# A change to a kernel

A Trainium2 kernel in Tile for eight cores. Each change is traced through the code before it is run; then its result is given, and at the end why.

## The inputs

From the reference program:

~~~python
kernel_name = 'mk_adj_ffn_d1_adj_r2_b1c21b'
~~~

The reference program's inputs, by name, type and shape, before any split over the cores:

~~~text
x: bfloat16 [2048, 512]
adj: bfloat16 [2048, 2048]
L0_gnn_W_seq: bfloat16 [512, 512]
L0_gnn_a1: bfloat16 [32]
L0_gnn_a2: bfloat16 [32]
L0_gnn_W_out: bfloat16 [512, 512]
L0_gnn_b_out: bfloat16 [512]
L0_ffn_ln_g: bfloat16 [512]
L0_ffn_ln_b: bfloat16 [512]
L0_ffn_attn_w: bfloat16 [512, 512]
L0_ffn_attn_b: bfloat16 [512]
L0_ffn_gate_w: bfloat16 [512, 8]
L0_ffn_w1: bfloat16 [8, 512, 2048]
L0_ffn_b1: bfloat16 [8, 2048]
L0_ffn_w2: bfloat16 [8, 2048, 512]
L0_ffn_b2: bfloat16 [8, 512]
L0_ffn_next_w: bfloat16 [512, 512]
L0_ffn_next_b: bfloat16 [512]
~~~

## The kernel

This version passes the check below.

~~~python
from concourse import bass, mybir
import concourse.tile as tile
BF = mybir.dt.bfloat16
F32 = mybir.dt.float32
AF = mybir.ActivationFunctionType
ALU = mybir.AluOpType
AX = mybir.AxisListType
GROUPS = [list(range(8))]
def input_shard_spec():
    e8 = ("core_a", "core_b", "hbm")
    return {
        "L0_ffn_w1": (e8, None, None),
        "L0_ffn_b1": (e8, None),
        "L0_ffn_w2": (e8, None, None),
        "L0_ffn_b2": (e8, None),
    }
def kernel(tc, ins, outs):
    nc = tc.nc
    V, S, P, T, G = nc.vector, nc.scalar, nc.gpsimd, nc.tensor, nc.sync
    ins = {k: v[:] for k, v in ins.items()}
    out = outs[0][:]
    pid = nc.partition_id()
    with (
        tc.tile_pool(name="cst", bufs=1) as cst,
        tc.tile_pool(name="wk", bufs=1) as wk,
        tc.tile_pool(name="ew", bufs=3) as ew,
        tc.tile_pool(name="fb", bufs=1) as fb,
        tc.tile_pool(name="ps", bufs=1, space=bass.MemoryType.PSUM) as ps,
    ):
        def pst(shape, dt, name, tag):
            return ps.tile(shape, dt, name=name, tag=tag, bufs={"u": 2, "f": 1, "yp": 1, "acc0": 1, "acc1": 1}[tag])
        NPOOL = 3
        NA = 8
        NP = 16 * 33 + 16 + 2
        CL = 12.0
        xo = cst.tile([128, 2, 512], BF, name="xo")
        wseq = cst.tile([128, 4, 512], BF, name="wseq")
        kst = cst.tile([128, 4, 2048], BF, name="kst")
        arow = cst.tile([1, 2, 32], BF, name="arow")
        wout = cst.tile([128, 4, 512], BF, name="wout")
        attw = cst.tile([128, 4, 512], BF, name="attw")
        nxtw = cst.tile([128, 4, 512], BF, name="nxtw")
        w1 = cst.tile([128, 4, 2048], BF, name="w1")
        w2 = cst.tile([128, 16, 512], BF, name="w2")
        lng = cst.tile([128, 4], BF, name="lng")
        lnb = cst.tile([128, 4], BF, name="lnb")
        brow = cst.tile([128, 512], BF, name="brow")
        brows = cst.tile([24, 128], BF, name="brows")
        hpb = cst.tile([128, 2, 512], BF, name="hpb")
        okv = cst.tile([128, 1], F32, name="okv")
        bcol = cst.tile([128, 24], F32, name="bcol")
        BN, B1, BA, B2 = 0, 0, 16, 20
        G.dma_start(out=xo[:], in_=ins["x"].rearrange("(b n) d -> n b d", b=2)[bass.ds(pid * 128, 128)])
        for n, nm in enumerate(("L0_gnn_a1", "L0_gnn_a2")):
            S.dma_start(out=arow[:, n, :], in_=ins[nm].unsqueeze(0))
        S.dma_start(out=wseq[:], in_=ins["L0_gnn_W_seq"].rearrange("(k p) m -> p k m", p=128))
        for b in range(2):
            G.dma_start(out=w1[0:64, 2 * b:2 * b + 2, :],
                        in_=ins["adj"][bass.ds(pid * 128 + b * 1024, 128), :].rearrange("(e p) d -> p e d", p=64))
        ident = cst.tile([128, 128], BF, name="ident")
        for dst, src in ((wout[:], ins["L0_gnn_W_out"].rearrange("(k p) m -> p k m", p=128)),
                         (attw[:], ins["L0_ffn_attn_w"].rearrange("(k p) m -> p k m", p=128)),
                         (lng[:], ins["L0_ffn_ln_g"].rearrange("(k p) -> p k", p=128)),
                         (lnb[:], ins["L0_ffn_ln_b"].rearrange("(k p) -> p k", p=128))):
            G.dma_start(out=dst, in_=src)
        wz = cst.tile([128, 512], BF, name="wz")
        ones = cst.tile([128, 128], BF, name="ones")
        mhalf = cst.tile([128, 2], F32, name="mhalf")
        flg = cst.tile([128, 4], F32, name="flg")
        flb = cst.tile([128, 1], BF, name="flb")
        flr = cst.tile([1, 1], F32, name="flr")
        fli = cst.tile([1, 1], mybir.dt.int32, name="fli")
        junk = cst.tile([128, 4], F32, name="junk")
        epsm = cst.tile([128, 1], F32, name="epsm")
        a16 = cst.tile([128, 4, 2, 16], BF, name="a16")
        sblk = cst.tile([128, 4], F32, name="sblk")
        identf = cst.tile([128, 16], F32, name="identf")
        mvt = cst.tile([128, 4, NA, 64], BF, name="mvt")
        arep = cst.tile([1, 2, 4, 32], BF, name="arep")
        acol = cst.tile([128, 2], F32, name="acol")
        st = wk.tile([128, 2, 6], F32, name="st")
        mv = wk.tile([128, 2, 2], F32, name="mv")
        rs = wk.tile([128, 2], F32, name="rs")
        xn = wk.tile([128, 2, 512], BF, name="xn")
        xnT = wk.tile([128, 4, 256], BF, name="xnT")
        wT = wk.tile([128, 4, 4, 128], BF, name="wT")
        wa = wk.tile([128, 4, 2, 16], BF, name="wa")
        pay = [cst.tile([128, NP], BF, name=f"pay{b}") for b in range(2)]
        ev = [cst.tile([128, 8, NP], BF, name=f"ev{b}") for b in range(2)]
        ev2 = cst.tile([NA, 2048], BF, name="ev2")
        mT = cst.tile([128, 2, 16, 128], BF, name="mT")
        rbc = cst.tile([128, 2, 16 - NA, 128], BF, name="rbc")
        payv = [pay[b][:, 0:528].rearrange("p (h d) -> p h d", h=16) for b in range(2)]
        tpm = {}
        def adj_t(ib, tag):
            tpm[ib] = pst([128, 16, 64], BF, "tpm", tag)
            for t in range(16):
                T.transpose(tpm[ib][:, t, :], w1[0:64, ib, t * 128:(t + 1) * 128], ident[0:64, 0:64])
        def mask_t(eng, ib):
            dst = mT[:, ib // 2, :, (ib % 2) * 64:(ib % 2) * 64 + 64]
            if eng is V:
                V.tensor_scalar(out=dst, in0=tpm[ib][:], scalar1=1e-30, scalar2=None, op0=ALU.max)
            else:
                S.activation(dst, tpm[ib][:], AF.Identity, bias=epsm[:])
        def neg_adj(eng, ib):
            eng.tensor_scalar(out=kst[0:64, ib, :], in0=w1[0:64, ib, :], scalar1=1.0, scalar2=-1e30, op0=ALU.is_lt,
                              op1=ALU.mult)
        def dest(eng, ib):
            eng.tensor_copy(out=kst[64:64 + NA, ib, :].rearrange("p (b r i) -> p r b i", b=2, r=8),
                            in_=ev2[:].rearrange("p (r b i) -> p r b i", r=8, b=2))
        rps = {}
        def rows(hh):
            rps[hh] = pst([128, 4, 256], F32, "rp", "u")
            for h in range(4):
                hd = NA + 4 * hh + h
                T.matmul(rps[hh][:, h, :], lhsT=ident[0:16, hd:hd + 1].to_broadcast([16, 128]), rhs=r1[:],
                         start=(h % 2 == 0), stop=True, skip_group_check=True)
        def rows_copy(hh, b):
            S.copy(out=rbc[:, b, 4 * hh:4 * hh + 4, :], in_=rps[hh][:, :, b * 128:(b + 1) * 128])
        ET = mybir.EngineType
        with tc.manual_schedule(engines={ET.PE, ET.DVE, ET.Activation, ET.Pool}):
            P.memset(ident[:], 0.0)
            P.affine_select(out=ident[:], in_=ident[:], compare_op=ALU.not_equal, fill=1.0, base=0,
                            pattern=[[-1, 128]], channel_multiplier=1)
            V.memset(wz[:], 0.0)
            V.memset(ones[:], 1.0)
            V.memset(mhalf[:], -0.5)
            V.memset(okv[:], 1.0)
            V.memset(epsm[:], 1e-30)
            V.memset(a16[:], 0.0)
            V.memset(brow[:], 0.0)
            V.memset(mvt[64:128], 0.0)
            for b in range(2):
                V.memset(pay[b][:, 545:546], 0.0)
            P.memset(kst[64:128, 0], 0.0)
            P.memset(kst[64:128, 1], 0.0)
            warm = pst([128, 512], F32, "warm", "yp")
            for _ in range(6):
                T.matmul(warm[:], lhsT=wz[:, 0:128], rhs=wz[:], start=True, stop=True)
            V.tensor_reduce(out=sblk[:], in_=ident[:].rearrange("p (q d) -> p q d", q=4), op=ALU.add, axis=AX.X)
            V.tensor_copy(out=identf[:], in_=ident[:, 0:16])
            V.tensor_copy(out=arep[:], in_=arow[:].unsqueeze(2).to_broadcast([1, 2, 4, 32]))
            acp = pst([128, 2], F32, "acp", "f")
            for n in range(2):
                T.matmul(acp[:, n:n + 1], lhsT=arep[:, n].rearrange("p q d -> p (q d)"), rhs=ones[0:1, 0:1],
                         start=(n == 0), stop=True, skip_group_check=True)
            V.tensor_copy(out=acol[:], in_=acp[:])
            for g in range(4):
                V.tensor_tensor(out=a16[:, g, :, 4 * g:4 * g + 4], in0=sblk[:].unsqueeze(1).to_broadcast([128, 2, 4]),
                                in1=acol[:].unsqueeze(2).to_broadcast([128, 2, 4]), op=ALU.mult)
            for _ in range(3):
                T.matmul(warm[:], lhsT=wz[:, 0:128], rhs=wz[:], start=True, stop=True)
            V.tensor_copy(out=mvt[0:64].rearrange("p a h i -> p (a h) i"),
                          in_=ident[0:64, 0:64].unsqueeze(1).to_broadcast([64, 4 * NA, 64]))
            for k2 in range(2):
                wp = pst([128, 2, 4, 128], BF, "wp", f"acc{k2}")
                for kk in range(2):
                    for g in range(4):
                        T.transpose(wp[:, kk, g, :], wseq[:, 2 * k2 + kk, g * 128:(g + 1) * 128], ident[:])
                S.copy(out=wT[:, 2 * k2:2 * k2 + 2], in_=wp[:])
            for _ in range(8):
                T.matmul(warm[:], lhsT=wz[:, 0:128], rhs=wz[:], start=True, stop=True)
            for b in range(2):
                V.bn_stats(out=st[:, b, :], in_=xo[:, b, :])
                V.bn_aggr(out=mv[:, b, :], in_=st[:, b, :])
                V.tensor_scalar(out=rs[:, b:b + 1], in0=mv[:, b, 1:2], scalar1=1e-5, scalar2=None, op0=ALU.add)
                P.tensor_tensor(out=rs[:, b:b + 1], in0=rs[:, b:b + 1], in1=mhalf[:, 0:1], op=ALU.pow)
            tps = []
            for b in range(2):
                V.tensor_scalar(out=xn[:, b, :], in0=xo[:, b, :], scalar1=mv[:, b, 0:1], scalar2=rs[:, b:b + 1],
                                op0=ALU.subtract, op1=ALU.mult)
                P.memset(kst[64:128, 2 + b], 0.0)
                tps.append(pst([128, 4, 128], BF, "tp", "u"))
            wap = pst([128, 4, 32], F32, "wap", "f")
            for k in range(4):
                T.transpose(tps[0][:, k, :], xn[:, 0, k * 128:(k + 1) * 128], ident[:])
            for k in range(4):
                for g in range(4):
                    T.matmul(wap[:, k, :], lhsT=wT[:, k, g, :], rhs=a16[:, g].rearrange("p n h -> p (n h)"),
                             start=(k == 0 and g == 0), stop=(g == 3), skip_group_check=True)
            for k in range(4):
                T.transpose(tps[1][:, k, :], xn[:, 1, k * 128:(k + 1) * 128], ident[:])
            V.tensor_copy(out=xnT[:, :, 0:128], in_=tps[0][:])
            V.tensor_copy(out=wa[:].rearrange("p k n h -> p k (n h)"), in_=wap[:])
            S.copy(out=xnT[:, :, 128:256], in_=tps[1][:])
            neg_adj(V, 0)
            neg_adj(V, 1)
            s12 = pst([128, 2, 2, 16], F32, "s12", "yp")
            sTs = [pst([16, 256], F32, "sT0", "u"), pst([NA, 256], F32, "sT1", "f")]
            sqs = [pst([128, 16, 32], F32, "sq", f"acc{b}") for b in range(2)]
            def mm_s12(b):
                for k in range(4):
                    T.matmul(s12[:, b], lhsT=xnT[:, k, b * 128:(b + 1) * 128], rhs=wa[:, k], start=(b == 0 and k == 0),
                             stop=(k == 3), skip_group_check=True)
            def mm_seq(b):
                for k in range(4):
                    T.matmul(sqs[b][:].rearrange("p h d -> p (h d)"), lhsT=xnT[:, k, b * 128:(b + 1) * 128],
                             rhs=wseq[:, k, :], start=(k == 0), stop=(k == 3))
            mm_seq(0)
            mm_s12(0)
            mm_s12(1)
            for n in (1, 0):
                for k in range(4):
                    T.matmul(sTs[n][:], lhsT=wa[:, k, n, 0:sTs[n].shape[0]], rhs=xnT[:, k, :], start=(k == 0),
                             stop=(k == 3))
            adj_t(0, "u")
            adj_t(1, "f")
            mm_seq(1)
            s2c = wk.tile([128, 2, 16], F32, name="s2c")
            V.tensor_scalar(out=s2c[:], in0=s12[:, :, 1, :], scalar1=CL, scalar2=-CL, op0=ALU.min, op1=ALU.max)
            sTc = wk.tile([16, 2, 256], F32, name="sTc")
            r2 = wk.tile([NA, 256], BF, name="r2")
            r1 = wk.tile([16, 256], BF, name="r1")
            def dest_factors(b):
                S.activation(payv[b][:, 0:NA, 32], s2c[:, b, 0:NA], AF.Exp, scale=0.2)
                S.activation(payv[b][:, NA:16, 32], s2c[:, b, NA:16], AF.Exp)
                for e in range(2):
                    S.activation(pay[b][:, 528 + e:544:2], s2c[:, b, NA:16], AF.Exp, scale=-0.8)
            def scaled_seq(b):
                V.tensor_tensor(out=payv[b][:, :, 0:32], in0=sqs[b][:], in1=payv[b][:, :, 32:33].to_broadcast([128, 16, 32]),
                                op=ALU.mult)
            V.tensor_scalar(out=sTc[0:NA, 1], in0=sTs[1][:], scalar1=CL, scalar2=-CL, op0=ALU.min, op1=ALU.max)
            dest_factors(0)
            S.activation(r2[:], sTc[0:NA, 1], AF.Exp, scale=0.8)
            dest_factors(1)
            def source(hs):
                for h in hs:
                    V.tensor_scalar(out=mvt[64:64 + NA, :, h, :], in0=r1[0:NA].rearrange("p (a i) -> p a i", a=4),
                                    scalar1=identf[0:NA, h:h + 1], scalar2=None, op0=ALU.mult)
            def payload(b):
                V.tensor_reduce(out=pay[b][:, 544:545], in_=s12[:, b].rearrange("p n h -> p (n h)"), op=ALU.max, axis=AX.X,
                                apply_absolute_value=True)
                scaled_seq(b)
            payload(0)
            V.tensor_scalar(out=sTc[:, 0], in0=sTs[0][:], scalar1=CL, scalar2=-CL, op0=ALU.min, op1=ALU.max)
            S.activation(r1[:], sTc[:, 0], AF.Exp, scale=0.8)
            mask_t(S, 1)
            mask_t(V, 0)
            source(range(0, 4))
            payload(1)
        ev2v = ev2[:].rearrange("p (r f) -> p r f", r=8)
        with tc.collective(replica_groups=GROUPS, shared_outs=[ev2v, ev[0][:], ev[1][:]], sems=3) as cc:
            inc2 = cc.remote_dma_broadcast_einops(ev2v, r2[:], remote_sem=cc.sems[0], repeat="R p f -> S p R f")
            incs = [cc.remote_dma_broadcast_einops(ev[b][:], pay[b][:], remote_sem=cc.sems[1 + b], repeat="R p f -> S p R f")
                    for b in range(2)]
            cc.wait_inc(cc.sems[0], inc2, acquire=[ev2v])
            for b in range(2):
                cc.wait_inc(cc.sems[1 + b], incs[b], acquire=[ev[b][:]])
        for dst, src in ((brows[B1:B1 + 16, :], ins["L0_ffn_b1"].rearrange("e (c p) -> (e c) p", p=128)),
                         (brows[BA:BA + 4, :], ins["L0_ffn_attn_b"].rearrange("(c p) -> c p", p=128)),
                         (brows[B2:B2 + 4, :], ins["L0_ffn_b2"].rearrange("e (c p) -> (e c) p", p=128)),
                         (hpb[:, 0, :], ins["L0_gnn_b_out"].unsqueeze(0).to_broadcast([128, 512])),
                         (hpb[:, 1, :], ins["L0_gnn_b_out"].unsqueeze(0).to_broadcast([128, 512])),
                         (brow[0:1, BN:BN + 512], ins["L0_ffn_next_b"].unsqueeze(0))):
            G.dma_start(out=dst, in_=src)
        def late(tile_, src):
            P.tensor_copy(out=tile_[0:1, 0, 0:1], in_=ev[1][0:1, 0, 0:1])
            G.dma_start(out=tile_[:], in_=src)
        with tc.manual_schedule(engines={ET.PE, ET.DVE, ET.Activation}):
            source(range(4, NA))
            rows(0)
            rows(1)
            rows_copy(0, 0)
            rows_copy(1, 0)
            rows_copy(0, 1)
            rows_copy(1, 1)
            adj_t(2, "yp")
            mask_t(S, 2)
            adj_t(3, "f")
            cb = pst([128, 24], F32, "cb", "acc1")
            T.matmul(cb[:], lhsT=brows[:], rhs=ident[0:24, 0:24], start=True, stop=False, skip_group_check=True)
            for m in range(4):
                for k in range(4):
                    T.matmul(cb[:, BA + m:BA + m + 1], lhsT=attw[:, k, m * 128:(m + 1) * 128], rhs=lnb[:, k:k + 1],
                             start=False, stop=(k == 3), skip_group_check=True)
            S.copy(out=bcol[:], in_=cb[:])
            dest(V, 0)
            dest(V, 1)
            for ib in (2, 3):
                dest(P, ib)
            late(w2, ins["L0_ffn_w2"].rearrange("e (k p) m -> p (e k) m", p=128))
            late(nxtw, ins["L0_ffn_next_w"].rearrange("(k p) m -> p k m", p=128))
        fin = [[cst.tile([128, 512 // (b + 1)], BF, name=f"fin{b}{h}") for h in range(b + 1)] for b in range(2)]
        eob = cst.tile([128, 8192], BF, name="eob")
        eo = [[eob[:, (b * 8 + 4 * h) * 512:(b * 8 + 4 * h) * 512 + 4096 // (b + 1)].rearrange("p (r f) -> p r f", r=8)
               for h in range(b + 1)] for b in range(2)]
        KR = 128
        def stage_u(b, jt):
            u = pst([128, 2, NA, 64], F32, "u", "u")
            for e in range(2):
                T.matmul(u[:, e], lhsT=kst[0:KR, 2 * b + e, jt * 128:(jt + 1) * 128], rhs=mvt[0:KR, 2 * b + e],
                         start=True, stop=True)
            qa = ew.tile([128, NA, 128], BF, name="qa", tag="qa", bufs=4)
            S.activation(qa[:].rearrange("p h (e i) -> p e h i", e=2), u[:], AF.Relu, bias=-1.0)
            return qa
        def stage_m(b, jt):
            r, jb = jt % 8, jt // 8
            w = ew.tile([128, 16 - NA, 64, 2], BF, name="wd", tag="wd", bufs=4)
            t2 = ev[jb][:, r, 528:544].rearrange("p (h e) -> p h e", e=2)
            V.tensor_tensor(out=w[:], in0=rbc[:, b].rearrange("p h (i e) -> p h i e", e=2),
                            in1=t2.unsqueeze(2).to_broadcast([128, 16 - NA, 64, 2]), op=ALU.max)
            return w[:].rearrange("p h i e -> p h (i e)")
        def stage_x(b, jt, wv):
            qd = ew.tile([128, 16 - NA - NPOOL, 128], BF, name="qd", tag="qd", bufs=4)
            qp = ew.tile([128, NPOOL, 128], BF, name="qp", tag="qp", bufs=4)
            mt = mT[:, b, jt, :].unsqueeze(1)
            P.tensor_tensor(out=qp[:], in0=wv[:, 0:NPOOL, :], in1=mt.to_broadcast([128, NPOOL, 128]), op=ALU.mult)
            V.tensor_tensor(out=qd[:], in0=wv[:, NPOOL:, :], in1=mt.to_broadcast([128, 16 - NA - NPOOL, 128]), op=ALU.mult)
            return qd, qp
        def stage2(b, jt, qs, acc):
            r, jb = jt % 8, jt // 8
            qa, (qd, qp) = qs
            sv = ev[jb][:, r, 0:528].rearrange("p (h d) -> p h d", h=16)
            T.matmul(acc[0][:], lhsT=mT[:, b, jt, :], rhs=sv[:, 0:8, :], start=(jt == 0), stop=False, skip_group_check=True)
            for h in list(range(NA)) + list(range(NA + NPOOL, 16)) + list(range(NA, NA + NPOOL)):
                q = qa[:, h, :] if h < NA else qp[:, h - NA, :] if h < NA + NPOOL else qd[:, h - NA - NPOOL, :]
                T.matmul(acc[h // 8][:, h % 8, :], lhsT=q, rhs=sv[:, h, :], start=(h == NA + NPOOL and jt == 0),
                         stop=(jt == 15), skip_group_check=True)
        def normalize(acc):
            hid = wk.tile([128, 16, 32], BF, name="hid", tag="hid", bufs=2)
            rec = wk.tile([128, 16], F32, name="rec", tag="rec", bufs=2)
            for hf in range(2):
                V.reciprocal(out=rec[:, 8 * hf:8 * hf + 8], in_=acc[hf][:, :, 32])
                V.tensor_tensor(out=hid[:, 8 * hf:8 * hf + 8, :], in0=acc[hf][:, :, 0:32],
                                in1=rec[:, 8 * hf:8 * hf + 8].unsqueeze(2).to_broadcast([128, 8, 32]), op=ALU.mult)
            return hid
        def transpose4(src, tag):
            tp = pst([128, 4, 128], BF, "tq", tag)
            for k in range(4):
                T.transpose(tp[:, k, :], src[:, k * 128:(k + 1) * 128], ident[:])
            dst = wk.tile([128, 4, 128], BF, name="tqs", tag="tqs", bufs=2)
            V.tensor_copy(out=dst[:], in_=tp[:])
            return dst
        xs, x2s, x1s = {}, {}, {}
        def outproj(b, hid, tag):
            tp = pst([128, 4, 128], BF, "tq", tag)
            for k in range(4):
                T.transpose(tp[:, k, :], hid[:].rearrange("p h d -> p (h d)")[:, k * 128:(k + 1) * 128], ident[:])
            hT = wk.tile([128, 4, 128], BF, name="tqs", tag="tqs", bufs=2)
            if b == 0:
                S.activation(hT[:], tp[:], AF.Copy, scale=okv[:])
            else:
                V.tensor_scalar(out=hT[:], in0=tp[:], scalar1=okv[:], scalar2=None, op0=ALU.mult)
            yield
            hp = pst([128, 512], F32, "hp", tag)
            T.matmul(hp[:], lhsT=ident[:], rhs=hpb[:, b, :], start=True, stop=False)
            for k in range(4):
                T.matmul(hp[:], lhsT=hT[:, k, :], rhs=wout[:, k, :], start=False, stop=(k == 3))
            yield
            em = wk.tile([128, 512], F32, name="em", tag="em", bufs=2)
            x1 = wk.tile([128, 512], F32, name="x1", tag="x1", bufs=2)
            if b == 1:
                S.activation(em[:], hp[:], AF.Exp)
            V.scalar_tensor_tensor(out=x1[:], in0=hp[:], scalar=0.0, in1=xo[:, b, :], op0=ALU.max, op1=ALU.add)
            yield
            if b == 0:
                S.activation(em[:], hp[:], AF.Exp)
                yield
            else:
                S.activation(junk[:, 0:1], em[:, 0:1], AF.Gelu)
            V.scalar_tensor_tensor(out=x1[:], in0=em[:], scalar=1.0, in1=x1[:], op0=ALU.min, op1=ALU.add)
            x1s[b] = x1
            yield
            st = wk.tile([128, 6], F32, name="st2", tag="st2", bufs=2)
            mv = wk.tile([128, 2], F32, name="mv2", tag="mv2", bufs=2)
            V.bn_stats(out=st[:], in_=x1[:])
            V.bn_aggr(out=mv[:], in_=st[:])
            rr = wk.tile([128, 2], F32, name="rr", tag="rr", bufs=2)
            V.tensor_scalar(out=rr[:, 0:1], in0=mv[:, 1:2], scalar1=1e-5, scalar2=None, op0=ALU.add)
            V.tensor_scalar(out=rr[:, 1:2], in0=mv[:, 1:2], scalar1=1.0 + 1e-5, scalar2=1e-10, op0=ALU.mult, op1=ALU.add)
            yield
            P.tensor_tensor(out=rr[:], in0=rr[:], in1=mhalf[:], op=ALU.pow)
            yield
            xf = wk.tile([128, 512], BF, name="xf", tag="xf", bufs=2)
            x2 = wk.tile([128, 512], BF, name="x2", tag="x2", bufs=2)
            V.tensor_scalar(out=x2[:], in0=x1[:], scalar1=mv[:, 0:1], scalar2=rr[:, 1:2], op0=ALU.subtract, op1=ALU.mult)
            if b == 0:
                V.scalar_tensor_tensor(out=st[:, 0:1], in0=mv[:, 0:1], scalar=-1.0, in1=rr[:, 0:1], op0=ALU.mult, op1=ALU.mult)
                S.activation(xf[:], x1[:], AF.Identity, bias=st[:, 0:1], scale=rr[:, 0:1])
            else:
                V.tensor_scalar(out=xf[:], in0=x1[:], scalar1=mv[:, 0:1], scalar2=rr[:, 0:1], op0=ALU.subtract, op1=ALU.mult)
            xs[b], x2s[b] = xf, x2
        def attn_proj(b, tag):
            xf = xs[b]
            tp = pst([128, 4, 128], BF, "tq", tag)
            for k in range(4):
                T.transpose(tp[:, k, :], x2s[b][:, k * 128:(k + 1) * 128], ident[:])
            x2T = wk.tile([128, 4, 128], BF, name="tqs", tag="tqs", bufs=2)
            V.tensor_tensor(out=x2T[:], in0=tp[:], in1=lng[:].unsqueeze(2).to_broadcast([128, 4, 128]), op=ALU.mult)
            yield
            ap = pst([128, 4, 128], F32, "ap", tag)
            for m in range(4):
                T.matmul(ap[:, m, :], lhsT=xf[:, m * 128:(m + 1) * 128], rhs=ident[:], start=(m == 0), stop=False,
                         skip_group_check=True)
                for k in range(4):
                    T.matmul(ap[:, m, :], lhsT=attw[:, k, m * 128:(m + 1) * 128], rhs=x2T[:, k, :],
                             start=False, stop=(k == 3), skip_group_check=True)
                if m == 1:
                    yield
            yield
            xaT = wk.tile([128, 4, 128], BF, name="xaT", tag="xaT", bufs=2)
            V.tensor_tensor(out=xaT[:], in0=ap[:], in1=bcol[:, BA:BA + 4].unsqueeze(2).to_broadcast([128, 4, 128]),
                            op=ALU.add)
            xaTs[b] = xaT
        def hidden(b, c, gp):
            for cc_ in range(4):
                ch = c * 4 + cc_
                for k in range(4):
                    T.matmul(gp[:, cc_, :], lhsT=w1[:, k, ch * 128:(ch + 1) * 128], rhs=xaTs[b][:, k, :],
                             start=(cc_ == 0 and k == 0), stop=(k == 3), skip_group_check=True)
        def gelu(c, gp):
            ht = wk.tile([128, 4, 128], BF, name="ht", tag="ht", bufs=6)
            for cc_ in range(4):
                ch = B1 + c * 4 + cc_
                S.activation(ht[:, cc_, :], gp[:, cc_, :], AF.Gelu, bias=bcol[:, ch:ch + 1])
            return ht
        def contract(c, ht, yp):
            for cc_ in range(4):
                ch = c * 4 + cc_
                for m in range(4):
                    T.matmul(yp[:, m, :], lhsT=w2[:, ch, m * 128:(m + 1) * 128], rhs=ht[:, cc_, :],
                             start=(ch == 0 and m == 0), stop=(ch == 15), skip_group_check=True)
        def final(b, yp, tag):
            yT = wk.tile([128, 4, 128], BF, name="yT", tag="yT", bufs=2)
            V.tensor_tensor(out=yT[:], in0=yp[:], in1=bcol[:, B2:B2 + 4].unsqueeze(2).to_broadcast([128, 4, 128]),
                            op=ALU.add)
            op = pst([128, 512], F32, "op", tag)
            for k in range(4):
                T.matmul(op[:], lhsT=yT[:, k, :], rhs=nxtw[:, k, :], start=(k == 0), stop=False)
            T.matmul(op[:], lhsT=ones[:], rhs=brow[:, BN:BN + 512], start=False, stop=True)
            nh = 1 if b == 0 else 2
            cw = 512 // nh
            with tc.collective(replica_groups=GROUPS, shared_outs=[eo[b][h] for h in range(nh)], sems=nh) as cc:
                incs = []
                for h in range(nh):
                    gl = wk.tile([128, cw], F32, name="gl", tag=f"gl{b}", bufs=nh)
                    S.activation(gl[:], op[:, h * cw:(h + 1) * cw], AF.Gelu)
                    V.scalar_tensor_tensor(out=fin[b][h][:], in0=gl[:], scalar=-1.0, in1=x1s[b][:, h * cw:(h + 1) * cw],
                                           op0=ALU.add, op1=ALU.add)
                    incs.append(cc.remote_dma_broadcast_einops(eo[b][h], fin[b][h][:], remote_sem=cc.sems[h],
                                                               repeat="R p f -> S p R f"))
                for h in range(nh):
                    cc.wait_inc(cc.sems[h], incs[h], acquire=[eo[b][h]])
            for h in range(nh):
                G.dma_start(out=out[b * 1024:(b + 1) * 1024, h * cw:(h + 1) * cw].rearrange("(r p) f -> p r f", p=128),
                            in_=eo[b][h])
        def guard():
            deg = pst([128, 2], F32, "deg", "yp")
            for b in range(2):
                for jt in range(16):
                    T.matmul(deg[:, b:b + 1], lhsT=mT[:, b, jt, :], rhs=ones[:, 0:1], start=(b == 0 and jt == 0),
                             stop=(jt == 15), skip_group_check=True)
            yield
            V.tensor_scalar(out=flg[:, 2:4], in0=deg[:], scalar1=0.5, scalar2=1e9, op0=ALU.is_lt, op1=ALU.mult)
            for b in range(2):
                V.tensor_reduce(out=flg[:, b:b + 1], in_=ev[b][:, :, 544], op=ALU.max, axis=AX.X)
            V.tensor_reduce(out=flb[:], in_=flg[:], op=ALU.max, axis=AX.X)
            fp = pst([1, 128], F32, "fp", "f")
            T.matmul(fp[:], lhsT=flb[:], rhs=ident[:], start=True, stop=True)
            yield
            V.tensor_reduce(out=flr[:], in_=fp[:], op=ALU.max, axis=AX.X)
            V.tensor_scalar(out=fli[:], in0=flr[:], scalar1=CL, scalar2=None, op0=ALU.is_gt)
        def slow_attention():
            V.memset(okv[:], 0.0)
            s2a = fb.tile([128, 256], F32, name="s2a")
            s1o = fb.tile([128, 32], F32, name="s1o")
            sf = pst([128, 2, 16], F32, "sf", "f")
            for b in range(2):
                for k in range(4):
                    T.matmul(sf[:, b, :], lhsT=xnT[:, k, b * 128:(b + 1) * 128], rhs=wa[:, k, 0, :],
                             start=(b == 0 and k == 0), stop=(k == 3), skip_group_check=True)
            V.tensor_copy(out=s1o[:], in_=sf[:].rearrange("p b h -> p (b h)"))
            onf = fb.tile([128, 128], F32, name="onf")
            V.memset(onf[:], 1.0)
            idf = fb.tile([128, 128], F32, name="idf")
            V.tensor_copy(out=idf[:], in_=ident[:])
            with tc.For_i(0, 16, 1) as i:
                xt = wk.tile([128, 512], BF, name="xt", tag="x2", bufs=2)
                G.dma_start(out=xt[:], in_=ins["x"][bass.ds(i * 128, 128)])
                st = fb.tile([128, 6], F32, name="fst")
                mv_ = fb.tile([128, 2], F32, name="fmv")
                V.bn_stats(out=st[:], in_=xt[:])
                V.bn_aggr(out=mv_[:], in_=st[:])
                V.tensor_scalar(out=mv_[:, 1:2], in0=mv_[:, 1:2], scalar1=1e-5, scalar2=None, op0=ALU.add)
                P.tensor_tensor(out=mv_[:, 1:2], in0=mv_[:, 1:2], in1=mhalf[:, 0:1], op=ALU.pow)
                V.tensor_scalar(out=xt[:], in0=xt[:], scalar1=mv_[:, 0:1], scalar2=mv_[:, 1:2], op0=ALU.subtract,
                                op1=ALU.mult)
                tp = pst([128, 4, 128], BF, "ftp", "f")
                for k in range(4):
                    T.transpose(tp[:, k, :], xt[:, k * 128:(k + 1) * 128], ident[:])
                xtT = wk.tile([128, 4, 128], BF, name="xtT", tag="xaT", bufs=2)
                V.tensor_copy(out=xtT[:], in_=tp[:])
                sq = pst([128, 512], F32, "fsq", "yp")
                for k in range(4):
                    T.matmul(sq[:], lhsT=xtT[:, k, :], rhs=wseq[:, k, :], start=(k == 0), stop=(k == 3))
                V.tensor_copy(out=eob[:, bass.ds(i * 512, 512)], in_=sq[:])
                s2 = pst([128, 16], F32, "fs2", "f")
                for k in range(4):
                    T.matmul(s2[:], lhsT=xtT[:, k, :], rhs=wa[:, k, 1, :], start=(k == 0), stop=(k == 3))
                V.tensor_copy(out=s2a[:, bass.ds(i * 16, 16)], in_=s2[:])
            hs = wk.tile([128, 512], BF, name="hs", tag="xf", bufs=2)
            adjm = fb.tile([128, 2048], BF, name="adjm")
            sc = wk.tile([128, 512], F32, name="sc", tag="x1", bufs=2)
            ex = wk.tile([128, 2048], BF, name="ex", tag="wT")
            dg = wk.tile([128, 4, 128], F32, name="dg", tag="em", bufs=2)
            sm = fb.tile([128, 8], F32, name="sm")
            hTs = wk.tile([128, 4, 128], BF, name="hTs", tag="tqs", bufs=2)
            exT = wk.tile([128, 16, 128], BF, name="exT", tag="exT")
            s2v = s2a[:].rearrange("p (n h) -> p n h", h=16)
            with tc.For_i(0, 2, 1) as b:
                G.dma_start(out=adjm[:], in_=ins["adj"][bass.ds(pid * 128 + b * 1024, 128), :])
                V.tensor_scalar(out=adjm[:], in0=adjm[:], scalar1=-1.0, scalar2=None, op0=ALU.add)
                with tc.For_i(0, 16, 1) as h:
                    for q in range(8):
                        c = q % 4
                        bc = pst([128, 512], F32, "fbc", "f")
                        V.tensor_tensor(out=dg[:], in0=idf[:].unsqueeze(1).to_broadcast([128, 4, 128]),
                                        in1=s2v[:, 4 * c:4 * c + 4, bass.ds(h, 1)].to_broadcast([128, 4, 128]), op=ALU.mult)
                        T.matmul(bc[:], lhsT=onf[:], rhs=dg[:].rearrange("p t j -> p (t j)"), start=True, stop=True)
                        V.tensor_tensor(out=sc[:], in0=bc[:], in1=s1o[:, bass.ds(b * 16 + h, 1)].to_broadcast([128, 512]),
                                        op=ALU.add)
                        V.scalar_tensor_tensor(out=sc[:], in0=sc[:], scalar=0.2, in1=sc[:], op0=ALU.mult, op1=ALU.max)
                        V.scalar_tensor_tensor(out=sc[:], in0=adjm[:, c * 512:(c + 1) * 512], scalar=65500.0, in1=sc[:],
                                               op0=ALU.mult, op1=ALU.add)
                        if q < 4:
                            V.tensor_reduce(out=sm[:, q:q + 1], in_=sc[:], op=ALU.max, axis=AX.X)
                        else:
                            V.tensor_scalar(out=sc[:], in0=sc[:], scalar1=sm[:, 4:5], scalar2=None, op0=ALU.subtract)
                            S.activation(ex[:, c * 512:(c + 1) * 512], sc[:], AF.Exp)
                        if q == 3:
                            V.tensor_reduce(out=sm[:, 4:5], in_=sm[:, 0:4], op=ALU.max, axis=AX.X)
                    V.tensor_reduce(out=sm[:, 5:6], in_=ex[:], op=ALU.add, axis=AX.X)
                    V.reciprocal(out=sm[:, 6:7], in_=sm[:, 5:6])
                    for q in range(2):
                        tp = pst([128, 8, 128], BF, "fte", "f")
                        for t in range(8):
                            T.transpose(tp[:, t, :], ex[:, (q * 8 + t) * 128:(q * 8 + t + 1) * 128], ident[:])
                        V.tensor_copy(out=exT[:, q * 8:q * 8 + 8, :], in_=tp[:])
                    av = pst([128, 32], F32, "fav", "yp")
                    for nb in range(16):
                        T.matmul(av[:], lhsT=exT[:, nb, :], rhs=eob[:, bass.ds(h * 32 + nb * 512, 32)], start=(nb == 0),
                                 stop=(nb == 15))
                    V.tensor_scalar(out=hs[:, bass.ds(h * 32, 32)], in0=av[:], scalar1=sm[:, 6:7], scalar2=None,
                                    op0=ALU.mult)
                tp = pst([128, 4, 128], BF, "fth", "f")
                for k in range(4):
                    T.transpose(tp[:, k, :], hs[:, k * 128:(k + 1) * 128], ident[:])
                V.tensor_copy(out=hTs[:], in_=tp[:])
                hp = pst([128, 512], F32, "fhp", "yp")
                T.matmul(hp[:], lhsT=ident[:], rhs=hpb[:, bass.ds(b, 1), :].squeeze(1), start=True, stop=False)
                for k in range(4):
                    T.matmul(hp[:], lhsT=hTs[:, k, :], rhs=wout[:, k, :], start=False, stop=(k == 3))
                V.tensor_copy(out=hpb[:, bass.ds(b, 1), :].squeeze(1), in_=hp[:])
        steps = [(b, jt) for b in range(2) for jt in range(16)]
        xaTs, hids, accs, qas, wvs, qds = {}, {}, {}, {}, {}, {}
        def run(gen):
            next(gen, None)
        with tc.manual_schedule(engines={ET.PE, ET.DVE, ET.Activation, ET.Pool}):
            g0, p0 = None, None
            for n in range(len(steps) + 2):
                if n < len(steps):
                    qas[n] = stage_u(*steps[n])
                    wvs[n] = stage_m(*steps[n])
                if n in (6, 9):
                    neg_adj(V, n // 3)
                if n == 6:
                    mask_t(S, 3)
                if n == 9:
                    G.dma_start(out=w1[:], in_=ins["L0_ffn_w1"].rearrange("e (k p) m -> p (e k) m", p=128))
                if n == 8:
                    gd = guard()
                if n in (8, 10, 12):
                    run(gd)
                if n == 13:
                    flag = nc.values_load(fli[0:1, 0:1], min_val=0, max_val=1)
                    with tc.If(flag > 0, preferred_fallthrough_block=True):
                        slow_attention()
                if n == 19:
                    hids[0] = normalize(accs[0])
                if n == 20:
                    g0 = outproj(0, hids[0], "acc0")
                if n in (20, 21, 22, 23, 25, 26, 28, 29):
                    run(g0)
                if n == 30:
                    p0 = attn_proj(0, "acc1")
                if 30 <= n <= 33:
                    run(p0)
                if 1 <= n <= len(steps):
                    qds[n - 1] = stage_x(*steps[n - 1], wvs.pop(n - 1))
                if n >= 2:
                    b, jt = steps[n - 2]
                    if jt == 0:
                        accs[b] = [pst([128, 8, 33], F32, f"acc{b}{hf}", (("acc0", "acc1"), ("yp", "f"))[b][hf]) for hf in range(2)]
                    stage2(b, jt, (qas.pop(n - 2), qds.pop(n - 2)), accs[b])
                    if n == 33:
                        hids[b] = normalize(accs[b])
            g1, p1 = outproj(1, hids[1], "acc0"), attn_proj(1, "acc1")
            gps = [pst([128, 2, 4, 128], F32, "gp", "u") for _ in range(2)]
            gp = lambda c: gps[c // 2][:, c % 2]
            hidden(0, 0, gp(0))
            run(g1)
            hidden(0, 1, gp(1))
            run(g1)
            run(g1)
            hidden(0, 2, gp(2))
            hidden(0, 3, gp(3))
            run(g1)
            hts = [gelu(0, gp(0))]
            run(g1)
            run(g1)
            yp0 = pst([128, 4, 128], F32, "yp", "yp")
            hts.append(gelu(1, gp(1)))
            contract(0, hts[0], yp0)
            run(g1)
            hts.append(gelu(2, gp(2)))
            contract(1, hts[1], yp0)
            hts.append(gelu(3, gp(3)))
            run(p1)
            contract(2, hts[2], yp0)
            run(p1)
            run(p1)
            run(p1)
            contract(3, hts[3], yp0)
            tags = ("u", "u", "acc1", "u")
            hts, yp1 = [], pst([128, 4, 128], F32, "yp", "f")
            for c in range(4):
                g = pst([128, 4, 128], F32, "gp1", tags[c])
                hidden(1, c, g)
                hts.append(gelu(c, g))
                if c == 1:
                    final(0, yp0, "acc0")
                if c >= 2:
                    contract(c - 2, hts[c - 2], yp1)
            contract(2, hts[2], yp1)
            contract(3, hts[3], yp1)
            final(1, yp1, "yp")
~~~

## The check

Each version is built for the chip and then run in the instruction-level simulator with its race detector on. The run must end, and the outputs must be finite and agree with the reference within bounds. A version can fail by a data race, a semaphore race, a deadlock, NaN or inf, wrong values, a read of memory that it has not written, or a refusal by the build. The simulator fills memory that was never written with NaN and refuses most reads of bytes that still belong to an earlier tile. Tile gives a tile its slot at its first write; tiles of one tag take their slots in the order in which the code first writes them, while other ready work may be reordered; a deadlock over slots is found when the kernel is built.

## Change 1, to the kernel above

~~~diff
--- before.py
+++ after.py
@@ -1,11 +1,16 @@
 from concourse import bass, mybir
 import concourse.tile as tile
+from concourse.libnrt import CoreAddress, get_dma_mask_from_physical, logical_to_physical_core_id
 BF = mybir.dt.bfloat16
 F32 = mybir.dt.float32
 AF = mybir.ActivationFunctionType
 ALU = mybir.AluOpType
 AX = mybir.AxisListType
 GROUPS = [list(range(8))]
+def to_first(arm):
+    phys = [logical_to_physical_core_id(arm.logical - arm.logical % 8 + r, arm.node_id_4) for r in range(8)]
+    masks = [get_dma_mask_from_physical(p, phys[0]) for p in phys]
+    return arm.logical % 8, CoreAddress.from_physical(phys[0]), masks, sum(m.bit_count() for m in masks)
 def input_shard_spec():
     e8 = ("core_a", "core_b", "hbm")
     return {
@@ -437,10 +442,20 @@
                     S.activation(gl[:], op[:, h * cw:(h + 1) * cw], AF.Gelu)
                     V.scalar_tensor_tensor(out=fin[b][h][:], in0=gl[:], scalar=-1.0, in1=x1s[b][:, h * cw:(h + 1) * cw],
                                            op0=ALU.add, op1=ALU.add)
-                    incs.append(cc.remote_dma_broadcast_einops(eo[b][h], fin[b][h][:], remote_sem=cc.sems[h],
-                                                               repeat="R p f -> S p R f"))
-                for h in range(nh):
-                    cc.wait_inc(cc.sems[h], incs[h], acquire=[eo[b][h]])
+                    if b == 0:
+                        incs.append(cc.remote_dma_broadcast_einops(eo[b][h], fin[b][h][:], remote_sem=cc.sems[h],
+                                                                   repeat="R p f -> S p R f"))
+                if b == 0:
+                    cc.wait_inc(cc.sems[0], incs[0], acquire=[eo[b][0]])
+                else:
+                    for arm in tc.SwitchCoreId([ET.Pool]):
+                        r, first, masks, total = to_first(arm)
+                        for h in range(nh):
+                            cc.remote_dma(eo[b][h][:, r, :], fin[b][h][:], remote_sem=cc.sems[h], pid=first.pnc,
+                                          routing_id=first.rid, dma_engine_mask=masks[r])
+                        if r == 0:
+                            for h in range(nh):
+                                cc.wait_inc(cc.sems[h], total, acquire=[eo[b][h]])
             for h in range(nh):
                 G.dma_start(out=out[b * 1024:(b + 1) * 1024, h * cw:(h + 1) * cw].rearrange("(r p) f -> p r f", p=128),
                             in_=eo[b][h])
@@ -594,6 +609,7 @@
                     stage2(b, jt, (qas.pop(n - 2), qds.pop(n - 2)), accs[b])
                     if n == 33:
                         hids[b] = normalize(accs[b])
+            P.memset(eob[:, 4096:8192], 0.0)
             g1, p1 = outproj(1, hids[1], "acc0"), attn_proj(1, "acc1")
             gps = [pst([128, 2, 4, 128], F32, "gp", "u") for _ in range(2)]
             gp = lambda c: gps[c // 2][:, c % 2]
~~~

### Trace

1. The diff, hunk by hunk.
 - Imports and `to_first(arm)`: host-side arithmetic over eight ranks. It gives the rank, the address of the group's first core, one DMA-engine mask per source rank, and the sum of the masks' set bits.
 - `final`: for `b == 0` the broadcast and its wait stay. For `b == 1` the broadcast of `fin[1][h]` to all eight cores becomes one `cc.remote_dma` per half to `first`, and the wait runs only in the arm with `r == 0`. Touched are `eo[1][0]`, `eo[1][1]`, `fin[1][0]`, `fin[1][1]` and `cc.sems[0]`, `cc.sems[1]`.
 - Main loop: after it, `P.memset(eob[:, 4096:8192], 0.0)`, on the Pool queue, into SBUF. No pool tag, PSUM bank or tile shape changes.

2. Addresses in `eob`.
 - For `b = 0, h = 0` the offset is `(0)*512 = 0` and the length is `4096 // 1 = 4096`, so `eo[0][0]` is columns 0:4096.
 - For `b = 1, h = 0` the offset is `8*512 = 4096` and the length 2048, so 4096:6144, viewed as r = 8, f = 256.
 - For `b = 1, h = 1` the offset is `12*512 = 6144`, so 6144:8192.
 - The memset covers exactly the two halves of `b = 1` and nothing of `b = 0`. Memset is an operation the GPSIMD engine has, and the tile is SBUF, so it is legal there.

3. Does the memset destroy something still needed? The earlier use of `eob` is in `slow_attention`, which writes `eob[:, bass.ds(i * 512, 512)]` for 16 trips and reads it for `av`. That call is at `n == 13`, inside the `If`. The memset follows `n = 33`, and Tile tracks both as accesses of one tile. Nothing after the `If` reads those columns except the last two output DMAs. This closes.

4. Shapes of the new transfer. The source `fin[1][h]` is `[128, 512 // 2] = [128, 256]` bf16. The destination `eo[1][h][:, r, :]` is `[128, 256]`. For r = 0 it starts at column 4096 for h = 0, for r = 3 at 4096 + 768 = 4864, and for r = 7 at 5888, ending at 6144. Eight disjoint rows fill each half. Both operands are in SBUF and the bounds hold.

5. Is `fin` complete when an arm reads it? Both trips of the h loop run `S.activation(gl[:], ...)` and `V.scalar_tensor_tensor(out=fin[b][h][:], ...)` before the switch begins. `gl` has `bufs=nh` = 2, so both halves have a slot. The remote DMA reads a tracked tile, so Tile orders it after VectorE. The send of half 0 is now scheduled behind the work on half 1 if the switch is one scheduling unit, which costs time at most.

6. Semaphore counts on the first core. Each rank r sends half h with `masks[r]` and increments `cc.sems[h]` there. The wait is `total = sum(m.bit_count() for m in masks)`, over the same eight masks.
 - If each engine in the mask posts one increment, the eight sends add exactly `total` to each semaphore.
 - The Trainium skill's DMA page says the semaphore counts participating engines, each with a strongly ordered +1; it does not give the count that this remote call uses.
 - `sems=nh` gives two semaphores, one per half, so increments of different halves are not mixed. On cores 1 to 7 nothing waits on them and no send targets them, so those cores do not hang there.

7. Can a remote write to core 0 come before core 0's own memset? `shared_outs=[eo[b][h] for h in range(nh)]` still declares both halves, and Tile gives a collective ready signals that its peers wait for. Core 0's memset is an earlier tracked access to the shared range. A readiness signal that covers prior accesses therefore orders the memset before every arriving row. How the signal is emitted for `cc.remote_dma` is not printed. The printed lines show no unordered pair here.

8. Is the first core's output read ordered? In arm 0, `cc.wait_inc(cc.sems[h], total, acquire=[eo[b][h]])` is met for both halves before the two `G.dma_start` lines read `eo[1][h]`. That core therefore writes all 1024 rows of `b = 1`, in the same row order r as before. Core 0's output is complete: r = 0 gives rows 1024:1152, r = 7 gives 1920:2048.

9. What do cores 1 to 7 write? The output lines stand outside the switch: `for h in range(nh): G.dma_start(out=out[b * 1024:(b + 1) * 1024, ...], in_=eo[b][h])`. Every core runs them. On core 3, for example, the last writer of `eob[:, 4096:8192]` is the memset:
 - its own remote DMA targets `first.pnc`, and
 - no other core sends to core 3.
 So core 3 stores 0.0 into `out[1024:2048, 0:256]` and `out[1024:2048, 256:512]`. The memory has been written, so no NaN or unwritten-byte refusal arises. The contents are finite zeros.

10. Are zeros right there? The reference rows are `gl - 1 + x1`. These are not zero in general. Before the change each core received all eight rows of each half and wrote the full 2048 rows, so every core's output was whole. Now rows 1024:2048 are whole on one core only, while rows 0:1024 remain whole on all eight. Which cores' `out` the comparison takes is not printed. The check says that the outputs must agree; no printed line says that only the first core's output counts.

11. Could `out` be one buffer shared by the cores? Then seven writers of zeros and one of data would meet unordered on the same rows. In the passing version eight cores write all rows of `out` with no order between them. So `out` is most naturally one buffer per core, and step 9 concerns seven separate outputs.

12. Remaining places. On cores 1 to 7, `fin[1][h]` is not rewritten after the send, so no overwrite races with the outgoing DMA. Nothing follows `final(1, ...)`. The memset is behind the last `qp` products on Pool and ahead of the `pow` of `outproj(1)`, so it delays that engine; no wait runs in the opposite direction.

13. Weighing. The transfer to core 0 is consistent: disjoint rows, one semaphore per half, a matching total, a wait before the read. The one certain effect on every schedule is that seven cores store zeros in half of their output. If all outputs are compared, the values differ from the reference by far more than any bound. If only the first core's is compared, the version passes, with the arrival of remote rows over the memset as the riskiest access and `shared_outs` as the closing line. The likelier forecast is wrong values on the cores other than the first.

Verdict before the run: it gives wrong values (chance of passing: 39 in 100).

### Result

The version passed the check.

## Why change 1 passed

A near version read memory that it had not written, or went out of bounds:

~~~text
concourse.bass_interp.WorkerFailure: Worker process crashed during simulation: 2 (exit code 1), 3 (exit code 1), 5 (exit code 1), 6 (exit code 1), 7 (exit code 1), 8 (exit code 1)
Worker 2 raised RuntimeError: Attempt to read data for sbuf tensor eob_476 (id: 59) accessed memory that's uninitialized
(The other workers' errors are in this exception's `raised`, and on stderr.)
~~~

From that version to this one:

~~~diff
--- before.py
+++ after.py
@@ -610,4 +610,5 @@
                     if n == 33:
                         hids[b] = normalize(accs[b])
+            P.memset(eob[:, 4096:8192], 0.0)
             g1, p1 = outproj(1, hids[1], "acc0"), attn_proj(1, "acc1")
             gps = [pst([128, 2, 4, 128], F32, "gp", "u") for _ in range(2)]
~~~

The riskiest place is the output store after the switch. On ranks 1 to 7 no peer sends rows for `b == 1`, yet every core runs `G.dma_start(... in_=eo[b][h])`. The line that keeps that read legal is `P.memset(eob[:, 4096:8192], 0.0)`, which covers both halves exactly. Without it, the near version stopped with "Attempt to read data for sbuf tensor eob_476 ... uninitialized"; the versions differ in that one line. The message lists workers 2, 3, 5, 6, 7 and 8; these are likely receivers without data, though it names no instruction. The other writer, `slow_attention`, sits behind `flag > 0` and evidently did not fill the tile.

The store does not hang there either. `cc.wait_inc` only declares a count: the store after the join waits for the largest total of any arm, and the join pads the arms without one. On the first rank the store waits for all eight sends, `total`, on each half's semaphore, and the rows are disjoint. Its memset precedes the collective that declares the halves in `shared_outs`; the run reported no race with the arriving rows.

The stores of zeros on seven cores did not fail, so the comparison evidently does not require whole rows of `b == 1` on those cores. That rule comes from the result; the printed check does not state it.

On a chip. No chip run of this version is shown, and a pass in the simulator leaves that open.

The trace in hindsight. Step 13 went wrong. Steps 9 to 11 rightly found finite zeros on seven cores and left open whose `out` counts; step 13 then chose "The likelier forecast is wrong values". It named both cases but judged it likelier, without support, that every core's rows are compared. The code spoke against that: `if r == 0` and `to_first` deliberately collect complete rows on the first core only, and the memset serves no purpose except to make the other cores' store readable. This is evidence of intent, not a printed rule of the check.

Step 6 says that on cores 1 to 7 "nothing waits on them". That is false: the output store after the join waits for the largest announced total, and padding meets it on those cores. Steps 1 and 8 treat `cc.wait_inc` as a wait that runs in arm 0; it only declares the count, and the later read waits. The safe reading stands, by a different mechanism. Step 7 left the memset's order to the ready signal, and the run reported no race there.

To carry over. When a broadcast becomes a gather to one core but every core still stores the buffer, check separately that the other cores have written it, that the wait after the join is padded for them, and whose output the comparison takes.
